# A change to a kernel

A Trainium2 kernel in raw Bass. Each change is traced through the code before it is run; then its result is given, and at the end why.

## The inputs

From the reference program:

~~~python
kernel_name = 'mk_rec_standalone_d1_rec_r8_dde62c'
_drawn_inputs = setup_inputs
def setup_inputs(seed: int=0):
    np.random.seed(seed)
    _w = jnp.asarray
    def _rec_inputs():
        import jax
        import jax.numpy as jnp
        _rk = jax.random.key(seed)
        r_target_item = -9.80646e-05 + 1.00041 * jax.random.normal(jax.random.fold_in(_rk, 1), (2048, 128), jnp.float32)
        r_history_sequence = -9.97791e-05 + 0.999858 * jax.random.normal(jax.random.fold_in(_rk, 2), (2048, 200, 128), jnp.float32)
        r_mask = jax.random.randint(jax.random.fold_in(_rk, 3), (2048, 200), 0, 2, jnp.int32)
        return (r_target_item, r_history_sequence, r_mask)
    r_target_item, r_history_sequence, r_mask = _rec_inputs()
    def _L0_rec_setup():
        import jax, jax.numpy as jnp
        import numpy as np
        B, S, D = (512, 200, 128)
        A, H = (128, 4)
        HD = A // H
        SCALE = HD ** 0.5
        NEG = -1000000000.0
        key = jax.random.key(seed)
        ks = jax.random.split(key, 7)
        return {'target_item': jax.random.normal(ks[0], (B, D), dtype=jnp.float32), 'history_sequence': jax.random.normal(ks[1], (B, S, D), dtype=jnp.float32), 'mask': jax.random.randint(ks[2], (B, S), 0, 2, dtype=jnp.int32), 'W_q': jax.random.normal(ks[3], (D, A), dtype=jnp.float32) / np.sqrt(D), 'W_k': jax.random.normal(ks[4], (D, A), dtype=jnp.float32) / np.sqrt(D), 'W_v': jax.random.normal(ks[5], (D, A), dtype=jnp.float32) / np.sqrt(D), 'W_o': jax.random.normal(ks[6], (A, D), dtype=jnp.float32) / np.sqrt(A)}
    _L0_rec_all = _L0_rec_setup()
    _L0_rec_in = {k: v for k, v in _L0_rec_all.items() if k in ('W_q', 'W_k', 'W_v', 'W_o')}
    del _L0_rec_all
    return {'r_target_item': r_target_item, 'r_history_sequence': r_history_sequence, 'r_mask': r_mask, 'L0_rec_W_q': _L0_rec_in['W_q'], 'L0_rec_W_k': _L0_rec_in['W_k'], 'L0_rec_W_v': _L0_rec_in['W_v'], 'L0_rec_W_o': _L0_rec_in['W_o']}
def setup_inputs(seed=0):
    import zlib
    import numpy as np
    out = dict(_drawn_inputs(seed))
    spreads = {}
    factors = {}
    for name, (base, spread) in spreads.items():
        noise = np.random.default_rng([zlib.crc32(name.encode()), seed]).standard_normal(out[name].shape)
        drawn = base * np.exp(spread * noise) if base else spread * noise
        out[name] = jnp.asarray(drawn.astype(out[name].dtype))
    for name, factor in factors.items():
        out[name] = (out[name] * factor).astype(out[name].dtype)
    return out
~~~

## The kernel

This version passes the check below.

~~~python
from contextlib import ExitStack
import concourse.bass as bass
from concourse import mybir
ALU = mybir.AluOpType
ACT = mybir.ActivationFunctionType
AX = mybir.AxisListType
F32 = mybir.dt.float32
I32 = mybir.dt.int32
def target_attention(nc, target, history, mask, w_q, w_k, w_v, w_o, out):
    B, S, D = history.shape
    P = 128
    H = 4
    HD = D // H
    Q = 32
    T = 25
    J = S // T
    A = 4
    B4 = 4
    GROUP = A * B4
    PAIR = 2 * GROUP
    NP = B // PAIR
    RING = 3
    SLOTS = 2 * RING
    ROUND = RING * PAIR
    NR = (NP + RING - 1) // RING
    BLOCKS = 3
    HALVES = ((0, 12), (12, T))
    TQ = 7
    NEG = 1e9
    INV_SCALE = float(HD) ** -0.5
    LOOPS = (NP - 1) // RING - 1
    assert D == P and GROUP * J == P and S == T * J and NP == RING * (LOOPS + 1) + 1
    history_v = history.rearrange("b (j t) d -> (b j) t d", t=T)
    with ExitStack() as ctx:
        def sb(name, shape, dt=F32):
            return ctx.enter_context(nc.sbuf_tensor(name, shape, dt))
        def ps(name, shape):
            return ctx.enter_context(nc.psum_tensor(name, shape, F32))
        def sem(name):
            return ctx.enter_context(nc.semaphore(name))
        hist = [sb(f"hist{n}", [P, T, D]) for n in range(SLOTS)]
        blocks = [sb(f"blocks{n}", [P, T, 4, Q]) for n in range(BLOCKS)]
        u_pad = [sb(f"u_pad{n}", [P, 2, B4, 4, Q]) for n in range(RING)]
        p_pad = [sb(f"p_pad{n}", [P, T, 2, Q]) for n in range(RING)]
        mask_sb = [sb(f"mask{n}", [P, S], I32) for n in range(RING)]
        neg_score = [sb(f"neg_score{n}", [P, S]) for n in range(2)]
        neg_max = sb("neg_max", [P, 1])
        probs = sb("probs", [P, TQ * Q])
        probs_t = sb("probs_t", [P, TQ, Q])
        row_sum = [sb(f"row_sum{n}", [P, 1]) for n in range(RING)]
        inv_sum = [sb(f"inv_sum{n}", [P, 1]) for n in range(RING)]
        inv_ctx = sb("inv_ctx", [P, 2])
        ctx_sb = sb("ctx_sb", [P, 2, D])
        ctx_t = sb("ctx_t", [P, H, ROUND])
        out_sb = sb("out_sb", [ROUND, D])
        x_sb = sb("x_sb", [ROUND, D])
        x_t = sb("x_t", [P, ROUND])
        u_sb = sb("u_sb", [P, H, ROUND])
        w_in = sb("w_in", [P, 4, P])
        w_t = sb("w_t", [P, 3, P])
        w_qk = sb("w_qk", [P, H, P])
        w_vo = sb("w_vo", [P, H, P])
        ident = sb("ident", [P, P])
        own = sb("own", [P, 8])
        place_sel = sb("place_sel", [P, 4, 2, B4, J])
        rep_sel = sb("rep_sel", [P, 4, A, Q])
        to_ctx = sb("to_ctx", [P, 2, 2, 2, 2, B4, H])
        par_sel = sb("par_sel", [P, 2, Q])
        ps_s = [ps(f"ps_s{n}", [P, 512]) for n in range(RING)]
        ps_c = [ps(f"ps_c{n}", [P, 512]) for n in range(2)]
        ps_p = ps("ps_p", [P, 512])
        ps_u = ps("ps_u", [P, 512])
        ps_y = ps("ps_y", [P, 512])
        qk_loaded = sem("qk_loaded")
        vo_loaded = sem("vo_loaded")
        x_loaded = sem("x_loaded")
        hist_loaded = [[sem(f"hist_loaded{n}_{h}") for h in range(2)] for n in range(SLOTS)]
        mask_loaded = [sem(f"mask_loaded{n}") for n in range(RING)]
        out_stored = sem("out_stored")
        ident_zero = sem("ident_zero")
        ident_ready = sem("ident_ready")
        u_pad_zero = sem("u_pad_zero")
        probs_zero = sem("probs_zero")
        own_ready = sem("own_ready")
        sel_ready = sem("sel_ready")
        w_t_done = sem("w_t_done")
        w_t_copied = sem("w_t_copied")
        w_v_t_done = sem("w_v_t_done")
        w_v_t_copied = sem("w_v_t_copied")
        w_qk_done = sem("w_qk_done")
        w_qk_copied = sem("w_qk_copied")
        w_vo_done = sem("w_vo_done")
        w_vo_copied = sem("w_vo_copied")
        x_t_done = sem("x_t_done")
        x_t_copied = sem("x_t_copied")
        u_done = sem("u_done")
        u_copied = sem("u_copied")
        u_rep_done = sem("u_rep_done")
        u_pad_ready = sem("u_pad_ready")
        turned = sem("turned")
        scores_done = sem("scores_done")
        filled = sem("filled")
        masked = sem("masked")
        max_ready = sem("max_ready")
        exp_done = sem("exp_done")
        probs_turned = sem("probs_turned")
        inv_ready = sem("inv_ready")
        placed = sem("placed")
        expanded = sem("expanded")
        ctx_done = sem("ctx_done")
        inv_placed = sem("inv_placed")
        inv_copied = sem("inv_copied")
        ctx_scaled = sem("ctx_scaled")
        ctx_t_done = sem("ctx_t_done")
        ctx_t_copied = sem("ctx_t_copied")
        y_done = sem("y_done")
        y_copied = sem("y_copied")
        block = ctx.enter_context(nc.Block())
        def wait(eng, semaphore, count):
            if not isinstance(count, int) or count > 0:
                eng.wait_ge(semaphore, count)
        def rows_of(rnd):
            return min(ROUND, B - rnd * ROUND)
        @block.sync
        def _(sp):
            for n, w in enumerate((w_q, w_k)):
                sp.dma_start(w_in[:, n, :], w).then_inc(qk_loaded, 16)
            sp.dma_start(x_sb[:, :], target[0:ROUND, :]).then_inc(x_loaded, 16)
            for p in range(NP):
                for i in range(2):
                    g = 2 * p + i
                    for h, (t0, t1) in enumerate(HALVES):
                        wait(sp, ctx_done, 2 * (p - RING) + h + 1)
                        sp.dma_start(
                            hist[g % SLOTS][:, t0:t1, :], history_v[g * P:(g + 1) * P, t0:t1, :],
                        ).then_inc(hist_loaded[g % SLOTS][h], 16)
                    if i == 0:
                        wait(sp, masked, p - RING + 1)
                        rows = mask[p * Q:(p + 1) * Q, :]
                        sp.dma_start(mask_sb[p % RING][:, :],
                                     rows.unsqueeze(1).broadcast_to([Q, H, S])).then_inc(mask_loaded[p % RING], 16)
                    if p == 0 and i == 0:
                        for n, w in ((2, w_v), (3, w_o)):
                            sp.dma_start(w_in[:, n, :], w).then_inc(vo_loaded, 16)
                if p % RING == 1 and p // RING + 1 < NR:
                    r = p // RING + 1
                    wait(sp, x_t_done, r)
                    sp.dma_start(x_sb[0:rows_of(r), :],
                                 target[r * ROUND:r * ROUND + rows_of(r), :]).then_inc(x_loaded, 16)
            sp.wait_ge(out_stored, 16 * NR)
        @block.gpsimd
        def _(pool):
            pool.memset(ident[:, :], 0.0).then_inc(ident_zero, 1)
            pool.wait_ge(ident_zero, 1)
            pool.affine_select(out=ident[:, :], in_=ident[:, :], compare_op=ALU.not_equal, fill=1.0,
                               base=0, pattern=[[-1, P]], channel_multiplier=1).then_inc(ident_ready, 1)
            for pad in u_pad:
                pool.memset(pad[:, :, :, :, :], 0.0).then_inc(u_pad_zero, 1)
            pool.memset(probs[:, :], 0.0).then_inc(probs_zero, 1)
            for n in range(2):
                pool.memset(neg_score[n][:, :], NEG).then_inc(filled, 1)
            pool.wait_ge(ident_ready, 1)
            for a in range(A):
                pool.tensor_copy(rep_sel[:, :, a, :],
                                 ident[:, :].rearrange("p (c d) -> p c d", c=4)).then_inc(sel_ready, 1)
            for l in range(2):
                pool.tensor_copy(place_sel[:, :, l], ident[:, :].rearrange("p (b x j) -> p x b j", b=B4, x=4),
                                 ).then_inc(sel_ready, 1)
            for alpha in range(2):
                for par in range(2):
                    pool.tensor_copy(
                        to_ctx[:, alpha, :, par],
                        ident[:, :].rearrange("p (b i l a h) -> p l i a b h", b=B4, i=2, l=2, a=2)[:, alpha],
                    ).then_inc(sel_ready, 1)
            shares = ident[:, :].rearrange("p (i e r) -> p e i r", i=2, e=2)
            pool.tensor_tensor(par_sel[:, :, :], shares[:, 0], shares[:, 1], ALU.add).then_inc(sel_ready, 1)
            for p in range(2, NP):
                pool.wait_ge(exp_done, p - 1)
                pool.memset(neg_score[p % 2][:, :], NEG).then_inc(filled, 1)
                if p % RING == 2 and p >= 2 * RING:
                    r = p // RING - 2
                    pool.wait_ge(y_copied, r + 1)
                    pool.dma_start(out[r * ROUND:(r + 1) * ROUND, :], out_sb[:, :]).then_inc(out_stored, 16)
            for r in range((NP - 3) // RING - 1, NR):
                pool.wait_ge(y_copied, r + 1)
                pool.dma_start(out[r * ROUND:r * ROUND + rows_of(r), :],
                               out_sb[0:rows_of(r), :]).then_inc(out_stored, 16)
        @block.tensor
        def _(pe):
            pe.wait_ge(ident_ready, 1)
            pe.wait_ge(qk_loaded, 32)
            for n in range(2):
                mm = pe.transpose(ps_p[:, n * P:(n + 1) * P], w_in[:, n, :], ident[:, :])
            mm.then_inc(w_t_done, 1)
            def transpose_target(r):
                pe.wait_ge(x_loaded, 16 * (r + 1))
                pe.transpose(ps_u[:, 0:ROUND], x_sb[:, :], ident[0:ROUND, 0:ROUND]).then_inc(x_t_done, 1)
            def combine(r):
                pe.wait_ge(x_t_copied, r + 1)
                for h in range(H):
                    mm = pe.matmul(ps_u[:, h * ROUND:(h + 1) * ROUND], w_qk[:, h, :], x_t[:, :],
                                   start=True, stop=True)
                mm.then_inc(u_done, 1)
            def replicate(p, ring, r):
                pe.wait_ge(u_copied, r + 1)
                wait(pe, u_pad_ready, p)
                for c in range(4):
                    mm = pe.matmul(
                        ps_u[:, :].rearrange("p (n c h) -> p c h n", c=4, h=H)[:, c],
                        rep_sel[:, c].rearrange("p a d -> p (a d)"),
                        u_sb[:, :, ring * PAIR:(ring + 1) * PAIR], start=True, stop=True)
                mm.then_inc(u_rep_done, 1)
            def scores(p, ring, i):
                pe.wait_ge(turned, 4 * p + 2 * i + 2)
                if i == 0:
                    pe.wait_ge(u_pad_ready, p + 1)
                slot = (2 * ring + i) % BLOCKS
                for c in range(4):
                    for b in range(B4):
                        mm = pe.matmul(
                            ps_s[ring][Q * b:Q * b + Q, 0:S].rearrange("p (t j) -> p t j", j=J),
                            u_pad[ring][:, i, b, c, :],
                            blocks[slot][:, :, c, J * b:J * b + J],
                            start=(i == 0 and c == 0), stop=(i == 1 and c == 3),
                        )
                mm.then_inc(scores_done, 1)
            def place(q):
                pe.wait_ge(probs_turned, q + 1)
                wait(pe, expanded, q)
                for x in range(4):
                    for alpha in range(2):
                        mm = pe.matmul(
                            ps_p[64 * alpha:64 * alpha + 64, 0:4 * TQ * 16].rearrange(
                                "p (q x i r) -> p x q i r", q=TQ, x=4, i=2)[:, x],
                            place_sel[:, x].rearrange("p l b j -> p (l b j)"),
                            probs_t[:, :, :].rearrange("p q (i l r) -> p l q i r", i=2, l=2)[:, alpha],
                            start=True, stop=True,
                        )
                mm.then_inc(placed, 1)
            def context(ring, half):
                t0, t1 = HALVES[half]
                for t in range(t0, t1, 2):
                    for alpha in range(2):
                        rows = slice(64 * alpha, 64 * alpha + 64)
                        for i in range(2):
                            for par in range(min(2, t1 - t)):
                                at = Q * (2 * i + par)
                                mm = pe.matmul(
                                    ps_c[alpha][at:at + Q, 0:D],
                                    p_pad[ring][rows, t + par, i, :],
                                    hist[2 * ring + i][rows, t + par, :],
                                    start=(t == 0), stop=(t + par + 2 >= T),
                                )
                mm.then_inc(ctx_done, 1)
            def place_inverse(q, ring, with_y=None):
                pe.wait_ge(inv_ready, q + 1)
                wait(pe, ctx_t_copied, q)
                if with_y is not None:
                    wait(pe, y_copied, with_y)
                for alpha in range(2):
                    mm = pe.matmul(
                        ps_y[:, 256 + alpha:257 + alpha],
                        to_ctx[:, alpha].rearrange("p i e a b h -> p (i e a b h)"),
                        inv_sum[ring][:, 0:1], start=True, stop=True)
                mm.then_inc(inv_placed, 1)
            def turn_context():
                for alpha in range(2):
                    mm = pe.matmul(ps_y[:, 64 * alpha:64 * alpha + 64], ctx_sb[:, alpha, :],
                                   par_sel[:, :, :].rearrange("p i r -> p (i r)"), start=True, stop=True)
                mm.then_inc(ctx_t_done, 1)
            def outputs(q):
                pe.wait_ge(ctx_t_copied, q)
                for h in range(H):
                    mm = pe.matmul(ps_y[0:ROUND, P:P + D], ctx_t[:, h, :], w_vo[:, h, :],
                                   start=(h == 0), stop=(h == H - 1))
                mm.then_inc(y_done, 1)
            def step(q, ring, r, first=False, ahead=True, replicates=True, combines=True):
                after = (ring + 1) % RING
                place(q)
                if replicates:
                    replicate(q + 2, (ring + 2) % RING, r + (1 if ring else 0))
                if ahead:
                    scores(q + 1, after, 0)
                pe.wait_ge(expanded, q + 1)
                if not first:
                    pe.wait_ge(ctx_scaled, 2 * q)
                    turn_context()
                context(ring, 0)
                whole = ring == 0 and not first
                if ring == 0 and combines:
                    pe.wait_ge(u_pad_ready, q + 3)
                    transpose_target(r + 1)
                if whole:
                    outputs(q)
                if ahead:
                    scores(q + 1, after, 1)
                if ring == 0 and combines:
                    combine(r + 1)
                context(ring, 1)
                place_inverse(q, ring, r if whole else None)
            transpose_target(0)
            pe.wait_ge(w_t_copied, 1)
            of_head = (ps_s[0], ps_s[1], ps_s[2], ps_c[0])
            for h in range(H):
                rows = slice(h * HD, (h + 1) * HD)
                pe.matmul(of_head[h][:, 0:P], w_t[rows, 0, :], w_t[rows, 1, :],
                          start=True, stop=True).then_inc(w_qk_done, 1)
            pe.wait_ge(w_qk_copied, 4)
            combine(0)
            pe.wait_ge(sel_ready, 11)
            replicate(0, 0, 0)
            replicate(1, 1, 0)
            pe.wait_ge(vo_loaded, 32)
            pe.transpose(ps_p[:, 2 * P:3 * P], w_in[:, 2, :], ident[:, :]).then_inc(w_v_t_done, 1)
            pe.wait_ge(w_v_t_copied, 1)
            for h in range(H):
                rows = slice(h * HD, (h + 1) * HD)
                pe.matmul(of_head[h][:, P:2 * P], w_t[rows, 2, :], w_in[rows, 3, :],
                          start=True, stop=True).then_inc(w_vo_done, 1)
            pe.wait_ge(w_vo_copied, 4)
            for i in range(2):
                scores(0, 0, i)
            step(0, 0, 0, first=True)
            with pe.Fori(0, LOOPS) as r:
                step(3 * r + 1, 1, r)
                step(3 * r + 2, 2, r)
                step(3 * r + 3, 0, r + 1)
            step(NP - 3, 1, NR - 2)
            step(NP - 2, 2, NR - 2, replicates=False)
            step(NP - 1, 0, NR - 1, ahead=False, replicates=False, combines=False)
            pe.wait_ge(ctx_scaled, 2 * NP)
            turn_context()
            outputs(NP)
        @block.scalar
        def _(act):
            act.wait_ge(w_t_done, 1)
            act.copy(w_t[:, 0:2, :], ps_p[:, 0:2 * P].rearrange("p (n c) -> p n c", n=2)).then_inc(w_t_copied, 1)
            def copy_target(r):
                act.wait_ge(x_t_done, r + 1)
                wait(act, u_done, r)
                act.copy(x_t[:, :], ps_u[:, 0:ROUND]).then_inc(x_t_copied, 1)
            def copy_combined(r):
                act.wait_ge(u_done, r + 1)
                wait(act, u_rep_done, min(RING * r, NP))
                act.copy(u_sb[:, :, :], ps_u[:, 0:H * ROUND].rearrange("p (h n) -> p h n", h=H)).then_inc(u_copied, 1)
            def spread(p):
                act.wait_ge(u_rep_done, p + 1)
                act.wait_ge(u_pad_zero, min(p + 1, RING))
                wait(act, scores_done, 2 * (p - RING) + 2)
                source = ps_u[:, :].rearrange("p (i a m h) -> p a i m h", i=2, a=A, h=H)
                for a in range(A):
                    pad = u_pad[p % RING][Q * a:Q * a + Q, 0, 0, 0, H * a:H * a + H]
                    to = bass.AP(pad.tensor, pad.offset, [list(pad.ap[0]), [16 * Q + 16, 2], [Q, 16], [1, H]])
                    op = act.copy(to, source[Q * a:Q * a + Q, a])
                op.then_inc(u_pad_ready, 1)
            def exponent(p):
                act.wait_ge(max_ready, p + 1)
                wait(act, probs_turned, p)
                wait(act, inv_ready, p - RING + 1)
                if p == 0:
                    act.wait_ge(probs_zero, 1)
                act.activation(probs[:, 0:S], neg_score[p % 2][:, :], ACT.Exp, bias=neg_max[:, 0:1],
                               scale=-1.0, accum_out=row_sum[p % RING][:, 0:1]).then_inc(exp_done, 1)
            def expand(p):
                act.wait_ge(placed, p + 1)
                act.wait_ge(own_ready, 1)
                wait(act, ctx_done, 2 * (p - RING) + 2)
                source = ps_p[:, 0:T * 16].rearrange("p (n l h) -> p l n h", l=2, h=H)
                for k in range(8):
                    op = act.activation(
                        p_pad[p % RING][:, :, :, H * k:H * k + H].rearrange("p t i h -> p (t i) h"),
                        source[:, k // 4], ACT.Copy, scale=own[:, k:k + 1])
                op.then_inc(expanded, 1)
            def finish(p):
                act.wait_ge(inv_placed, p + 1)
                act.copy(inv_ctx[:, :], ps_y[:, 256:258]).then_inc(inv_copied, 1)
                act.wait_ge(ctx_done, 2 * p + 2)
                act.wait_ge(inv_copied, p + 1)
                wait(act, ctx_t_done, p)
                for alpha in range(2):
                    act.activation(ctx_sb[:, alpha, :], ps_c[alpha][:, 0:D], ACT.Copy,
                                   scale=inv_ctx[:, alpha:alpha + 1]).then_inc(ctx_scaled, 1)
            def copy_context(p):
                act.wait_ge(ctx_t_done, p + 1)
                wait(act, y_done, p // RING)
                at = (p % RING) * PAIR
                act.copy(
                    ctx_t[:, :, at:at + PAIR].rearrange("p h (i l n) -> p i l n h", i=2, l=2),
                    ps_y[:, 0:P].rearrange("p (l i n h) -> p i l n h", l=2, i=2, h=H),
                ).then_inc(ctx_t_copied, 1)
            def store(r):
                act.wait_ge(y_done, r + 1)
                wait(act, out_stored, 16 * r)
                act.copy(out_sb[:, :], ps_y[0:ROUND, P:P + D]).then_inc(y_copied, 1)
            copy_target(0)
            of_head = (ps_s[0], ps_s[1], ps_s[2], ps_c[0])
            for h in range(H):
                act.wait_ge(w_qk_done, h + 1)
                act.mul(w_qk[:, h, :], of_head[h][:, 0:P], -INV_SCALE).then_inc(w_qk_copied, 1)
            copy_combined(0)
            spread(0)
            spread(1)
            act.wait_ge(w_v_t_done, 1)
            act.copy(w_t[:, 2, :], ps_p[:, 2 * P:3 * P]).then_inc(w_v_t_copied, 1)
            for h in range(H):
                act.wait_ge(w_vo_done, h + 1)
                act.copy(w_vo[:, h, :], of_head[h][:, P:2 * P]).then_inc(w_vo_copied, 1)
            for q in range(NP):
                exponent(q)
                if q >= 1:
                    finish(q - 1)
                expand(q)
                if q + 2 < NP:
                    spread(q + 2)
                if q >= 1:
                    copy_context(q - 1)
                if q % RING == 0 and q // RING + 1 < NR:
                    copy_target(q // RING + 1)
                if q % RING == 0 and q >= RING:
                    store(q // RING - 1)
                if q % RING == 0 and q // RING + 1 < NR:
                    copy_combined(q // RING + 1)
            finish(NP - 1)
            copy_context(NP - 1)
            store(NR - 1)
        @block.vector
        def _(dve):
            dve.wait_ge(ident_ready, 1)
            dve.tensor_reduce(own[:, :], ident[:, :].rearrange("p (l k j) -> p k l j", l=2, k=8),
                              AX.XY, ALU.add).then_inc(own_ready, 1)
            def turn(p, i, half):
                g = 2 * p + i
                t0, t1 = HALVES[half]
                dve.wait_ge(hist_loaded[g % SLOTS][half], 16 * (g // SLOTS + 1))
                wait(dve, scores_done, g - BLOCKS + 1)
                dve.transpose(
                    blocks[g % BLOCKS][:, t0:t1].rearrange("p t c k -> p (t c k)"),
                    hist[g % SLOTS][:, t0:t1, :].rearrange("p t d -> p (t d)"),
                ).then_inc(turned, 1)
            def maximum(p):
                dve.wait_ge(scores_done, 2 * p + 2)
                dve.wait_ge(filled, p + 1)
                dve.wait_ge(mask_loaded[p % RING], 16 * (p // RING + 1))
                dve.copy_predicated(neg_score[p % 2][:, :], mask_sb[p % RING][:, :],
                                    ps_s[p % RING][:, 0:S]).then_inc(masked, 1)
                dve.wait_ge(masked, p + 1)
                wait(dve, exp_done, p)
                dve.tensor_reduce(neg_max[:, 0:1], neg_score[p % 2][:, :], AX.X, ALU.min).then_inc(max_ready, 1)
            def turn_probs(p):
                dve.wait_ge(exp_done, p + 1)
                wait(dve, placed, p)
                dve.transpose(probs_t[:, :, :].rearrange("p q r -> p (q r)"), probs[:, :]).then_inc(probs_turned, 1)
            def inverse(p):
                wait(dve, inv_placed, p - RING + 1)
                dve.reciprocal(inv_sum[p % RING][:, :], row_sum[p % RING][:, :]).then_inc(inv_ready, 1)
            for p in range(NP + 1):
                if p < NP:
                    turn(p, 0, 0)
                if p >= 1:
                    maximum(p - 1)
                if p < NP:
                    turn(p, 0, 1)
                if p >= 1:
                    turn_probs(p - 1)
                    inverse(p - 1)
                if p < NP:
                    turn(p, 1, 0)
                    turn(p, 1, 1)
_INS = ["r_target_item", "r_history_sequence", "r_mask",
        "L0_rec_W_q", "L0_rec_W_k", "L0_rec_W_v", "L0_rec_W_o"]
def kernel(**inputs):
    import numpy as np
    import concourse.bacc as bacc
    from concourse.bass_utils import run_bass_kernel_spmd
    nc = bacc.Bacc("TRN2", target_bir_lowering=False, num_devices=1)
    arrays, args = {}, []
    for name in _INS:
        a = np.asarray(inputs[name])
        if name == "r_mask":
            a = a.reshape(-1, 2, 4, 4, 8, 25).transpose(0, 3, 1, 2, 5, 4).reshape(-1, 200)
        a = np.ascontiguousarray(a)
        arrays[name] = a
        args.append(nc.dram_tensor(name, a.shape, mybir.dt.from_np(a.dtype), kind="ExternalInput").ap())
    out = nc.dram_tensor("out", arrays["r_target_item"].shape, F32, kind="ExternalOutput").ap()
    target_attention(nc, *args, out)
    return run_bass_kernel_spmd(nc, [arrays], core_ids=[0]).results[0]["out"]
~~~

## The check

Each version is built for the chip and then run in the instruction-level simulator with its race detector on. The run must end, and the outputs must be finite and agree with the reference within bounds. A version can fail by a data race, a semaphore race, a deadlock, NaN or inf, wrong values, a read of memory that it has not written, or a refusal by the build. The simulator fills memory that was never written with NaN and refuses most reads of bytes that still belong to an earlier tile. The race detector takes semaphore waits and drains, with what follows from them, as order. Queue order serves between TensorE's matmuls and transposes, except in the row-tile case below; on another engine it does not order a compute instruction's write after an earlier compute instruction's read, whatever the distance. It also counts as data races, when nothing orders them, two engines on one PSUM bank and 32-partition quadrant, reads included; two matmuls from different row tiles of one tiling mode into one bank and quadrant; and two Pool instructions in which different Q7 cores both read or both write the same 16 partitions, the cores being counted from each operand's start partition. A wait on an engine's compute instruction covers its earlier compute instructions. Most reads of SBUF or PSUM bytes last written under another tensor's name are refused, padding included.

## Change 1, to the kernel above

~~~diff
--- before.py
+++ after.py
@@ -29,6 +29,7 @@
     NEG = 1e9
     INV_SCALE = float(HD) ** -0.5
     LOOPS = (NP - 1) // RING - 1
+    PAD = 0
     assert D == P and GROUP * J == P and S == T * J and NP == RING * (LOOPS + 1) + 1
     history_v = history.rearrange("b (j t) d -> (b j) t d", t=T)
     with ExitStack() as ctx:
@@ -45,11 +46,11 @@
         mask_sb = [sb(f"mask{n}", [P, S], I32) for n in range(RING)]
         neg_score = [sb(f"neg_score{n}", [P, S]) for n in range(2)]
         neg_max = sb("neg_max", [P, 1])
-        probs = sb("probs", [P, TQ * Q])
+        probs = [sb(f"probs{n}", [P, S]) for n in range(2)]
         probs_t = sb("probs_t", [P, TQ, Q])
-        row_sum = [sb(f"row_sum{n}", [P, 1]) for n in range(RING)]
-        inv_sum = [sb(f"inv_sum{n}", [P, 1]) for n in range(RING)]
-        inv_ctx = sb("inv_ctx", [P, 2])
+        row_sum = [sb(f"row_sum{n}", [P, 1]) for n in range(2)]
+        inv_sum = sb("inv_sum", [P, 1])
+        weights = sb("weights", [P, TQ * Q])
         ctx_sb = sb("ctx_sb", [P, 2, D])
         ctx_t = sb("ctx_t", [P, H, ROUND])
         out_sb = sb("out_sb", [ROUND, D])
@@ -63,8 +64,6 @@
         ident = sb("ident", [P, P])
         own = sb("own", [P, 8])
         place_sel = sb("place_sel", [P, 4, 2, B4, J])
-        rep_sel = sb("rep_sel", [P, 4, A, Q])
-        to_ctx = sb("to_ctx", [P, 2, 2, 2, 2, B4, H])
         par_sel = sb("par_sel", [P, 2, Q])
         ps_s = [ps(f"ps_s{n}", [P, 512]) for n in range(RING)]
         ps_c = [ps(f"ps_c{n}", [P, 512]) for n in range(2)]
@@ -80,7 +79,9 @@
         ident_zero = sem("ident_zero")
         ident_ready = sem("ident_ready")
         u_pad_zero = sem("u_pad_zero")
-        probs_zero = sem("probs_zero")
+        weights_zero = sem("weights_zero")
+        inv_ready = sem("inv_ready")
+        weighted = sem("weighted")
         own_ready = sem("own_ready")
         sel_ready = sem("sel_ready")
         w_t_done = sem("w_t_done")
@@ -95,7 +96,6 @@
         x_t_copied = sem("x_t_copied")
         u_done = sem("u_done")
         u_copied = sem("u_copied")
-        u_rep_done = sem("u_rep_done")
         u_pad_ready = sem("u_pad_ready")
         turned = sem("turned")
         scores_done = sem("scores_done")
@@ -104,13 +104,10 @@
         max_ready = sem("max_ready")
         exp_done = sem("exp_done")
         probs_turned = sem("probs_turned")
-        inv_ready = sem("inv_ready")
         placed = sem("placed")
         expanded = sem("expanded")
         ctx_done = sem("ctx_done")
-        inv_placed = sem("inv_placed")
-        inv_copied = sem("inv_copied")
-        ctx_scaled = sem("ctx_scaled")
+        ctx_copied = sem("ctx_copied")
         ctx_t_done = sem("ctx_t_done")
         ctx_t_copied = sem("ctx_t_copied")
         y_done = sem("y_done")
@@ -156,27 +153,39 @@
                                base=0, pattern=[[-1, P]], channel_multiplier=1).then_inc(ident_ready, 1)
             for pad in u_pad:
                 pool.memset(pad[:, :, :, :, :], 0.0).then_inc(u_pad_zero, 1)
-            pool.memset(probs[:, :], 0.0).then_inc(probs_zero, 1)
+            pool.memset(weights[:, :], 0.0).then_inc(weights_zero, 1)
             for n in range(2):
                 pool.memset(neg_score[n][:, :], NEG).then_inc(filled, 1)
             pool.wait_ge(ident_ready, 1)
-            for a in range(A):
-                pool.tensor_copy(rep_sel[:, :, a, :],
-                                 ident[:, :].rearrange("p (c d) -> p c d", c=4)).then_inc(sel_ready, 1)
             for l in range(2):
                 pool.tensor_copy(place_sel[:, :, l], ident[:, :].rearrange("p (b x j) -> p x b j", b=B4, x=4),
                                  ).then_inc(sel_ready, 1)
-            for alpha in range(2):
-                for par in range(2):
-                    pool.tensor_copy(
-                        to_ctx[:, alpha, :, par],
-                        ident[:, :].rearrange("p (b i l a h) -> p l i a b h", b=B4, i=2, l=2, a=2)[:, alpha],
-                    ).then_inc(sel_ready, 1)
             shares = ident[:, :].rearrange("p (i e r) -> p e i r", i=2, e=2)
             pool.tensor_tensor(par_sel[:, :, :], shares[:, 0], shares[:, 1], ALU.add).then_inc(sel_ready, 1)
-            for p in range(2, NP):
-                pool.wait_ge(exp_done, p - 1)
-                pool.memset(neg_score[p % 2][:, :], NEG).then_inc(filled, 1)
+            pool.wait_ge(u_pad_zero, RING)
+            def spread(p):
+                pool.wait_ge(u_copied, p // RING + 1)
+                wait(pool, scores_done, 2 * (p - RING) + 2)
+                at = (p % RING) * PAIR
+                source = u_sb[:, :, at:at + PAIR].rearrange("p h (i a b) -> p a i b h", i=2, a=A)
+                for k in range(4):
+                    wait(pool, u_pad_ready, 16 * p + 4 * k)
+                    for a in range(A):
+                        c = (a + k) % 4
+                        pad = u_pad[p % RING][Q * a:Q * a + Q, 0, 0, c, H * a:H * a + H]
+                        to = bass.AP(pad.tensor, pad.offset,
+                                     [list(pad.ap[0]), [16 * Q + 16, 2], [4 * Q, B4], [1, H]])
+                        pool.tensor_copy(to, source[Q * c:Q * c + Q, a]).then_inc(u_pad_ready, 1)
+            pool.wait_ge(sel_ready, 3)
+            spread(0)
+            spread(1)
+            for p in range(NP):
+                if p + 2 < NP:
+                    pool.wait_ge(exp_done, p + 1)
+                    pool.wait_ge(u_pad_ready, 16 * p + 32)
+                    pool.memset(neg_score[p % 2][:, :], NEG).then_inc(filled, 1)
+                    pool.wait_ge(filled, p + 3)
+                    spread(p + 2)
                 if p % RING == 2 and p >= 2 * RING:
                     r = p // RING - 2
                     pool.wait_ge(y_copied, r + 1)
@@ -193,6 +202,7 @@
                 mm = pe.transpose(ps_p[:, n * P:(n + 1) * P], w_in[:, n, :], ident[:, :])
             mm.then_inc(w_t_done, 1)
             def transpose_target(r):
+                wait(pe, u_copied, r)
                 pe.wait_ge(x_loaded, 16 * (r + 1))
                 pe.transpose(ps_u[:, 0:ROUND], x_sb[:, :], ident[0:ROUND, 0:ROUND]).then_inc(x_t_done, 1)
             def combine(r):
@@ -201,19 +211,10 @@
                     mm = pe.matmul(ps_u[:, h * ROUND:(h + 1) * ROUND], w_qk[:, h, :], x_t[:, :],
                                    start=True, stop=True)
                 mm.then_inc(u_done, 1)
-            def replicate(p, ring, r):
-                pe.wait_ge(u_copied, r + 1)
-                wait(pe, u_pad_ready, p)
-                for c in range(4):
-                    mm = pe.matmul(
-                        ps_u[:, :].rearrange("p (n c h) -> p c h n", c=4, h=H)[:, c],
-                        rep_sel[:, c].rearrange("p a d -> p (a d)"),
-                        u_sb[:, :, ring * PAIR:(ring + 1) * PAIR], start=True, stop=True)
-                mm.then_inc(u_rep_done, 1)
             def scores(p, ring, i):
                 pe.wait_ge(turned, 4 * p + 2 * i + 2)
                 if i == 0:
-                    pe.wait_ge(u_pad_ready, p + 1)
+                    pe.wait_ge(u_pad_ready, 16 * p + 16)
                 slot = (2 * ring + i) % BLOCKS
                 for c in range(4):
                     for b in range(B4):
@@ -252,17 +253,6 @@
                                     start=(t == 0), stop=(t + par + 2 >= T),
                                 )
                 mm.then_inc(ctx_done, 1)
-            def place_inverse(q, ring, with_y=None):
-                pe.wait_ge(inv_ready, q + 1)
-                wait(pe, ctx_t_copied, q)
-                if with_y is not None:
-                    wait(pe, y_copied, with_y)
-                for alpha in range(2):
-                    mm = pe.matmul(
-                        ps_y[:, 256 + alpha:257 + alpha],
-                        to_ctx[:, alpha].rearrange("p i e a b h -> p (i e a b h)"),
-                        inv_sum[ring][:, 0:1], start=True, stop=True)
-                mm.then_inc(inv_placed, 1)
             def turn_context():
                 for alpha in range(2):
                     mm = pe.matmul(ps_y[:, 64 * alpha:64 * alpha + 64], ctx_sb[:, alpha, :],
@@ -274,30 +264,25 @@
                     mm = pe.matmul(ps_y[0:ROUND, P:P + D], ctx_t[:, h, :], w_vo[:, h, :],
                                    start=(h == 0), stop=(h == H - 1))
                 mm.then_inc(y_done, 1)
-            def step(q, ring, r, first=False, ahead=True, replicates=True, combines=True):
+            def step(q, ring, r, first=False, ahead=True, combines=True):
                 after = (ring + 1) % RING
                 place(q)
-                if replicates:
-                    replicate(q + 2, (ring + 2) % RING, r + (1 if ring else 0))
                 if ahead:
                     scores(q + 1, after, 0)
                 pe.wait_ge(expanded, q + 1)
                 if not first:
-                    pe.wait_ge(ctx_scaled, 2 * q)
+                    pe.wait_ge(ctx_copied, 2 * q)
                     turn_context()
                 context(ring, 0)
-                whole = ring == 0 and not first
                 if ring == 0 and combines:
-                    pe.wait_ge(u_pad_ready, q + 3)
                     transpose_target(r + 1)
-                if whole:
+                if ring == 0 and not first:
                     outputs(q)
                 if ahead:
                     scores(q + 1, after, 1)
                 if ring == 0 and combines:
                     combine(r + 1)
                 context(ring, 1)
-                place_inverse(q, ring, r if whole else None)
             transpose_target(0)
             pe.wait_ge(w_t_copied, 1)
             of_head = (ps_s[0], ps_s[1], ps_s[2], ps_c[0])
@@ -307,9 +292,7 @@
                           start=True, stop=True).then_inc(w_qk_done, 1)
             pe.wait_ge(w_qk_copied, 4)
             combine(0)
-            pe.wait_ge(sel_ready, 11)
-            replicate(0, 0, 0)
-            replicate(1, 1, 0)
+            pe.wait_ge(sel_ready, 3)
             pe.wait_ge(vo_loaded, 32)
             pe.transpose(ps_p[:, 2 * P:3 * P], w_in[:, 2, :], ident[:, :]).then_inc(w_v_t_done, 1)
             pe.wait_ge(w_v_t_copied, 1)
@@ -321,14 +304,16 @@
             for i in range(2):
                 scores(0, 0, i)
             step(0, 0, 0, first=True)
+            for _ in range(PAD):
+                pe.nop()
             with pe.Fori(0, LOOPS) as r:
                 step(3 * r + 1, 1, r)
                 step(3 * r + 2, 2, r)
                 step(3 * r + 3, 0, r + 1)
             step(NP - 3, 1, NR - 2)
-            step(NP - 2, 2, NR - 2, replicates=False)
-            step(NP - 1, 0, NR - 1, ahead=False, replicates=False, combines=False)
-            pe.wait_ge(ctx_scaled, 2 * NP)
+            step(NP - 2, 2, NR - 2)
+            step(NP - 1, 0, NR - 1, ahead=False, combines=False)
+            pe.wait_ge(ctx_copied, 2 * NP)
             turn_context()
             outputs(NP)
         @block.scalar
@@ -341,26 +326,13 @@
                 act.copy(x_t[:, :], ps_u[:, 0:ROUND]).then_inc(x_t_copied, 1)
             def copy_combined(r):
                 act.wait_ge(u_done, r + 1)
-                wait(act, u_rep_done, min(RING * r, NP))
+                wait(act, u_pad_ready, 16 * RING * r)
                 act.copy(u_sb[:, :, :], ps_u[:, 0:H * ROUND].rearrange("p (h n) -> p h n", h=H)).then_inc(u_copied, 1)
-            def spread(p):
-                act.wait_ge(u_rep_done, p + 1)
-                act.wait_ge(u_pad_zero, min(p + 1, RING))
-                wait(act, scores_done, 2 * (p - RING) + 2)
-                source = ps_u[:, :].rearrange("p (i a m h) -> p a i m h", i=2, a=A, h=H)
-                for a in range(A):
-                    pad = u_pad[p % RING][Q * a:Q * a + Q, 0, 0, 0, H * a:H * a + H]
-                    to = bass.AP(pad.tensor, pad.offset, [list(pad.ap[0]), [16 * Q + 16, 2], [Q, 16], [1, H]])
-                    op = act.copy(to, source[Q * a:Q * a + Q, a])
-                op.then_inc(u_pad_ready, 1)
             def exponent(p):
                 act.wait_ge(max_ready, p + 1)
-                wait(act, probs_turned, p)
-                wait(act, inv_ready, p - RING + 1)
-                if p == 0:
-                    act.wait_ge(probs_zero, 1)
-                act.activation(probs[:, 0:S], neg_score[p % 2][:, :], ACT.Exp, bias=neg_max[:, 0:1],
-                               scale=-1.0, accum_out=row_sum[p % RING][:, 0:1]).then_inc(exp_done, 1)
+                wait(act, weighted, p - 1)
+                act.activation(probs[p % 2][:, :], neg_score[p % 2][:, :], ACT.Exp, bias=neg_max[:, 0:1],
+                               scale=-1.0, accum_out=row_sum[p % 2][:, 0:1]).then_inc(exp_done, 1)
             def expand(p):
                 act.wait_ge(placed, p + 1)
                 act.wait_ge(own_ready, 1)
@@ -372,14 +344,10 @@
                         source[:, k // 4], ACT.Copy, scale=own[:, k:k + 1])
                 op.then_inc(expanded, 1)
             def finish(p):
-                act.wait_ge(inv_placed, p + 1)
-                act.copy(inv_ctx[:, :], ps_y[:, 256:258]).then_inc(inv_copied, 1)
                 act.wait_ge(ctx_done, 2 * p + 2)
-                act.wait_ge(inv_copied, p + 1)
                 wait(act, ctx_t_done, p)
                 for alpha in range(2):
-                    act.activation(ctx_sb[:, alpha, :], ps_c[alpha][:, 0:D], ACT.Copy,
-                                   scale=inv_ctx[:, alpha:alpha + 1]).then_inc(ctx_scaled, 1)
+                    act.copy(ctx_sb[:, alpha, :], ps_c[alpha][:, 0:D]).then_inc(ctx_copied, 1)
             def copy_context(p):
                 act.wait_ge(ctx_t_done, p + 1)
                 wait(act, y_done, p // RING)
@@ -398,8 +366,6 @@
                 act.wait_ge(w_qk_done, h + 1)
                 act.mul(w_qk[:, h, :], of_head[h][:, 0:P], -INV_SCALE).then_inc(w_qk_copied, 1)
             copy_combined(0)
-            spread(0)
-            spread(1)
             act.wait_ge(w_v_t_done, 1)
             act.copy(w_t[:, 2, :], ps_p[:, 2 * P:3 * P]).then_inc(w_v_t_copied, 1)
             for h in range(H):
@@ -410,8 +376,6 @@
                 if q >= 1:
                     finish(q - 1)
                 expand(q)
-                if q + 2 < NP:
-                    spread(q + 2)
                 if q >= 1:
                     copy_context(q - 1)
                 if q % RING == 0 and q // RING + 1 < NR:
@@ -448,11 +412,16 @@
                 dve.tensor_reduce(neg_max[:, 0:1], neg_score[p % 2][:, :], AX.X, ALU.min).then_inc(max_ready, 1)
             def turn_probs(p):
                 dve.wait_ge(exp_done, p + 1)
+                if p == 0:
+                    dve.wait_ge(weights_zero, 1)
+                wait(dve, probs_turned, p)
+                dve.reciprocal(inv_sum[:, :], row_sum[p % 2][:, :]).then_inc(inv_ready, 1)
+                dve.wait_ge(inv_ready, p + 1)
+                dve.tensor_scalar(weights[:, 0:S], probs[p % 2][:, :], inv_sum[:, 0:1], None,
+                                  ALU.mult).then_inc(weighted, 1)
+                dve.wait_ge(weighted, p + 1)
                 wait(dve, placed, p)
-                dve.transpose(probs_t[:, :, :].rearrange("p q r -> p (q r)"), probs[:, :]).then_inc(probs_turned, 1)
-            def inverse(p):
-                wait(dve, inv_placed, p - RING + 1)
-                dve.reciprocal(inv_sum[p % RING][:, :], row_sum[p % RING][:, :]).then_inc(inv_ready, 1)
+                dve.transpose(probs_t[:, :, :].rearrange("p q r -> p (q r)"), weights[:, :]).then_inc(probs_turned, 1)
             for p in range(NP + 1):
                 if p < NP:
                     turn(p, 0, 0)
@@ -462,7 +431,6 @@
                     turn(p, 0, 1)
                 if p >= 1:
                     turn_probs(p - 1)
-                    inverse(p - 1)
                 if p < NP:
                     turn(p, 1, 0)
                     turn(p, 1, 1)
~~~

### Trace

1. The diff in order.
 - `PAD = 0` is new.
 - `probs` becomes two [128, 200] tiles, `row_sum` two, `inv_sum` one. `weights` [128, 224] is new. `inv_ctx`, `rep_sel` and `to_ctx` go.
 - Semaphores: `weights_zero`, `weighted` and `ctx_copied` come; `probs_zero`, `u_rep_done`, `inv_placed`, `inv_copied` and `ctx_scaled` go; `inv_ready` is kept.
 - Pool: selector copies shrink to 3 increments. `spread` moves from ScalarE to Pool and reads `u_sb`. The main loop becomes `range(NP)` with `exp_done` at p + 1, a `u_pad_ready` wait, the memset, a `filled` wait, then `spread(p + 2)`. The output DMA condition is unchanged.
 - TensorE: `replicate` and `place_inverse` go; `transpose_target` waits on `u_copied`; `scores` waits `16 * p + 16`.
 - ScalarE: `spread` and the inverse copy go; `exponent` and `copy_combined` get new waits.
 - VectorE: reciprocal, scale and transpose are joined in `turn_probs`.

2. Sizes. B = 2048 gives PAIR = 32, NP = 64, RING = 3, NR = 22, ROUND = 96, LOOPS = 20. SBUF changes by +704 (`probs`), +896 (`weights`), −2048 (`rep_sel`) and −1024 (`to_ctx`) bytes, so the total falls. `PAD = 0` emits no nop.

3. Does Pool's `spread` put the same values in the same places? Formerly `ps_u` held u[32c+d, h, n] at (n, c, h), and the copy wrote column 16i + 4a + h of block (i, b, c). Now quadrant c of `u_sb` is read at n = 16i + 4a + b, and the destination starts at block c with steps `16 * Q + 16` for i, `4 * Q` for b and 1 for h. The element is the same. Both operands are in SBUF, so Pool may touch them.

4. Do different Q7 cores meet on partitions? For one k, the four copies read four distinct quadrants and write four distinct ones. Between values of k, `wait(pool, u_pad_ready, 16 * p + 4 * k)` orders them. The 128-partition setup work before `spread(0)` is finished through `pool.wait_ge(sel_ready, 3)`, two `place_sel` copies plus `par_sel`. In the loop, at p = 0, `u_pad_ready >= 32` precedes the memset and `filled >= 3` follows it; the counts are 2 spreads of 16 and 2 + 1 memsets. These are exact.

5. Are the `u_sb` and `ps_u` handoffs ordered? `copy_combined(1)` waits `u_pad_ready >= 48`, which is spreads 0 to 2. `combine` waits for `x_t_copied`, and `transpose_target(r)` waits `u_copied >= r`, so TensorE does not write the bank while `copy_combined(r - 1)` reads it. Overwriting `u_pad` waits on `scores_done`, 2(p − 3) + 2.

6. Is the new `turn_probs` chain complete? Reciprocal to scaling is held by `inv_ready >= p + 1`, scaling to transpose by `weighted >= p + 1`, and the next scaling after the earlier transpose by `probs_turned >= p`. `exponent(p)` reuses `probs[p % 2]` and `row_sum[p % 2]` after `weighted >= p - 1`, which is pair p − 2. Columns 200 to 223 of `weights` come from Pool's memset, awaited at p = 0. Normalising each row before placing is the same arithmetic as scaling afterwards.

7. `place_inverse` carried waits on `ctx_t_copied` and `y_copied` for bank `ps_y`. What holds `turn_context` now? In step q it follows `ctx_copied >= 2q`, that is `finish(q - 1)`. On ScalarE that comes after `copy_context(q - 2)` and any `store` of iteration q − 1, and the wait covers earlier instructions. `outputs` waits `ctx_t_copied >= q`. No collision appears.

8. Early progress. Pool p = 0 needs `exp_done >= 1` and runs `spread(2)`. ScalarE iteration 0 ends in `copy_combined(1)`, needing spread 2, available since `exponent(0)` came first. Iteration 3 needs spread 5, which needs `exp_done >= 4` from `exponent(3)`, also earlier in that iteration. The u side moves.

9. Does the output side still move, given the shifted `exp_done` wait? ScalarE calls `store(q // RING - 1)` at q = 3, 6, 9 and so on. `store(0)` at q = 3 has no `out_stored` wait. `store(1)` at q = 6 has `wait(act, out_stored, 16 * r)` with r = 1, so it needs the DMA of round 0.

10. That DMA is issued by Pool under `if p % RING == 2 and p >= 2 * RING`. Its first p is 8, where r = 8 // 3 − 2 = 0. In the old loop p = 8 followed `exp_done >= p - 1`, i.e. 7, met by `exponent(6)`, which ScalarE issues at the head of iteration 6, before `store(1)`. In the new loop p = 8 first executes `pool.wait_ge(exp_done, p + 1)`, i.e. 9, met by `exponent(8)` in iteration 8.

11. Could anything else let Pool or ScalarE through? Pool is already stopped at p = 7, which needs `exp_done >= 8` from `exponent(7)`. ScalarE stands in iteration 6 at `store(1)` with `exp_done` = 7, its queue in order. `out_stored` is incremented only by Pool's DMAs, and none precedes p = 8. So ScalarE waits for Pool's round-0 DMA, and Pool waits for exponents behind that `store`. No timing avoids it. `copy_combined(3)`, behind `store(1)`, stays unissued too, so TensorE and VectorE starve.

12. Weighing. The handoffs in steps 4 to 7 show no race or unwritten read before this point, and no operand looks illegal. The cyclic wait at iteration 6 is certain on every schedule: `store(1)` on `out_stored >= 16` against Pool on `exp_done >= 8` and then 9. The forecast is a deadlock.

Verdict before the run: it deadlocks (chance of passing: 3 in 100).

### Result

The version deadlocked.

~~~text
DeadlockException: Deadlock detected!
simulate(): machine quiescent with 6 timeline(s) still parked — deadlock:
  Core 0: PL waits for ACT, ACT waits for PL.
  The program has branches, so an instruction said to be still to come may never run.
  Core 0: PL is stuck at I-967 (EventSemaphore, just before kernel.py:186): exp_done (Sem145) is 7 and must be >= 8. ACT I-3782 (Activation, kernel.py:334) would add 1, but comes 4 instructions after I-3776, where ACT is stuck; 56 more instructions would add to it.
  Core 0: ACT is stuck at I-3776 (TensorCopy, kernel.py:362): out_stored (Sem118) is 0 and must be >= 16. PL I-1019 (DMACopy, kernel.py:192) would add 16, but comes 40 instructions after I-967, where PL is stuck; 21 more instructions would add to it.
  Core 0: DVE is stuck at I-5363 (EventSemaphore, just before kernel.py:418): exp_done (Sem145) is 7 and must be >= 8. ACT I-3782 (Activation, kernel.py:334) would add 1, but comes 4 instructions after I-3776, where ACT is stuck; 56 more instructions would add to it.
  Core 0: SP is stuck at I-149 (DMACopy, kernel.py:131): ctx_done (Sem149) is 14 and must be >= 15. PE I-2756 (Matmult, kernel.py:249) adds 1 on each pass of its loop, and PE is stuck in that loop at I-2667; 11 more instructions would add to it.
  Core 0: PE is stuck at I-2667 (RegisterAlu, just before kernel.py:233): probs_turned (Sem146) is 7 and must be >= 8. DVE I-5369 (StreamTranspose, kernel.py:424) would add 1, but comes 4 instructions after I-5363, where DVE is stuck; 56 more instructions would add to it.
~~~

## Trying a fix

Steps 9 to 11 found it: ACT waits in `store(1)` for `out_stored` 16, while PL at p = 7 needs `exp_done` 8 and sees 7. Round r's DMA must follow p = 3r + 6; p = 63 stays excluded because the tail loop already stores round 19.

~~~diff
--- before.py
+++ after.py
@@ -187,5 +187,5 @@
                     pool.wait_ge(filled, p + 3)
                     spread(p + 2)
-                if p % RING == 2 and p >= 2 * RING:
+                if p % RING == 0 and 2 * RING <= p < NP - 1:
                     r = p // RING - 2
                     pool.wait_ge(y_copied, r + 1)
~~~

At p = 6 Pool needs `exp_done` 7, which `exponent(6)` supplies before `store(1)`, and `spread(8)` needs only `u_copied` 3. Iterations 6 to 60 send rounds 0 to 18, and the tail sends 19 to 21, so `out_stored` still ends at 352. `copy_combined(3)` gets its spreads before that DMA. The remaining risk is a hidden race beyond the old stopping point; the recounted handoffs show none. Chance of passing: 90 in 100.

The patched version passed the check.

The pass confirms that the earlier DMA breaks the cycle; the patched version was not run on a chip. It cures the fault and gives up no part of the change.

The cause says "must follow p = 3r + 6", but that is the latest place: the code also allows p = 3r + 5, with the tail starting at 20. The forecast's "only `u_copied` 3" is false: `spread(8)` also waits for `scores_done` 12 and `u_pad_ready`.

## Why change 1 failed

The rule comes from the code: a queue runs in order, so two queues that each wait for an instruction behind the other's wait never move. Before the change, Pool's loop wait was `pool.wait_ge(exp_done, p - 1)`, which an exponent ahead of the waiting `store` could meet. A chip would hang too (not run); the Trainium skill's page "Debugging Trainium Hangs" lists unsatisfiable semaphore waits as a cause.

The trace in hindsight. The trace's forecast was right, and steps 9 to 11 decided it.

Step 11 has one false link: "`copy_combined(3)`, behind `store(1)`, stays unissued too, so TensorE and VectorE starve". VectorE is parked on `exp_done` 8, which is the missing `exponent(7)`, and TensorE on `probs_turned` 8, which follows from that. `copy_combined(3)` feeds neither wait.

The trace named no second fault. The patched version passed with the handoffs of steps 4 to 7 unchanged, which settles those doubts for the simulator only.

To carry over. When a loop's wait is moved to a later count, recheck every other instruction in that loop, such as an output DMA, against the consumer that waits for it: the producer of the new count must not sit behind that consumer on its own queue.
